# A change to a kernel

A Trainium2 kernel in raw Bass. Each change is traced through the code before it is run; then its result is given, and at the end why.

## The kernel

This version passes the check below. Parts that the changes do not touch are left out, as marked.

~~~python
from contextlib import ExitStack
import concourse.bass as bass
from concourse import mybir
F32 = mybir.dt.float32
F32R = mybir.dt.float32r
BF16 = mybir.dt.bfloat16
I32 = mybir.dt.int32
U32 = mybir.dt.uint32
ALU = mybir.AluOpType
ACT = mybir.ActivationFunctionType
AX = mybir.AxisListType
P = 128
EPS = 1e-5
MASKED = -1e30
TAKEN = -3e38
def flamingo_two_layers(nc, x, ctx_2048, ctx_t, ctx_t_rev, g_xattn, g_ffn, lora_w, lora_bt, lora_biases,
                        ssm_kernel, ssm_d, w1, w2, w3, b1, b2, b3, wg, bg, head_halves, out):
    NB, S, DM = x.shape
    assert S == P and DM == 2 * P
    NH, HD = 16, DM // 16
    G = 4
    NG = NH // G
    NR = lora_biases.shape[0]
    NRT = NR // 2
    TOP = 8
    CH = ssm_d.shape[0]
    CD = P // CH
    L = DM
    NE, _, HF = w1.shape
    KF = HF // P
    NT = (2 * NB * S - NE) // P + NE
    SCALING = 2
    OH = 32
    sorted_x = nc.dram_tensor("sorted_x", [NT * P, DM], F32, kind="Internal").ap()
    sorted_y = nc.dram_tensor("sorted_y", [NT * P, DM], F32, kind="Internal").ap()
    kernels = nc.dram_tensor("kernels", [CH, P - 1 + L], F32, kind="Internal").ap()
    with ExitStack() as ctx:
        def sb(name, shape, dt=F32):
            return ctx.enter_context(nc.sbuf_tensor(name, shape, dt))
        def sem(name):
            return ctx.enter_context(nc.semaphore(name))
        X = sb("X", [P, NB, DM])
        HN = sb("HN", [P, NB, DM])
# ... lines 44 to 52 left out
        before = sb("before", [P, P], BF16)
# ... lines 54 to 60 left out
        stats = sb("stats", [P, NB, 6])
        mv = sb("mv", [P, NB, 2])
        ve = sb("ve", [P, NB])
        rstd = sb("rstd", [P, NB])
        minus_half = sb("minus_half", [P, NB])
        zeros = sb("zeros", [P, 2048])
        gl = sb("gl", [P, NB, NE])
        gmax = sb("gmax", [P, NB])
        gsum = sb("gsum", [P, NB])
        grec = sb("grec", [P, NB])
        top8 = sb("top8", [P, NB, 8])
        tidx = sb("tidx", [P, NB, 8], U32)
        tidf = sb("tidf", [P, NB, 8])
        wtok = sb("wtok", [P, NB, 2])
        pace = sb("pace", [P, 1])
        iota8 = sb("iota8", [P, NE], I32)
        iota8f = sb("iota8f", [P, NE])
        iota_rows = sb("iota_rows", [P, NE], I32)
        iota_rowsf = sb("iota_rowsf", [P, NE])
        iotat = sb("iotat", [P, 32], I32)
        iotatf = sb("iotatf", [P, 32])
        hot = sb("hot", [P, 2, NB, NE])
        chosen = sb("chosen", [P, NB, NE], BF16)
        over = sb("over", [P, NE, NE])
        tiles_of = sb("tiles_of", [P, NE])
        tiles_to = sb("tiles_to", [P, NE])
        onesr = sb("onesr", [P, NE])
        first_slot = sb("first_slot", [P, NE])
        rank = sb("rank", [P, NB, NE])
        slotf = sb("slotf", [P, NB, NE])
        pick = sb("pick", [P, 2, NB, NE])
        slot2f = sb("slot2f", [P, 2, NB])
        slot2 = sb("slot2", [P, 2, NB], I32)
        past = sb("past", [P, NT, NE])
        etf = sb("etf", [P, NT])
        et = sb("et", [P, NT], I32)
        tiles_to_i = sb("tiles_to_i", [P, NE], I32)
        s1h = sb("s1h", [P, 2, 2, HF], F32R)
        s1l = sb("s1l", [P, 2, 2, HF], F32R)
        s3h = sb("s3h", [P, 2, KF, DM], F32R)
        s3l = sb("s3l", [P, 2, KF, DM], F32R)
        HT = sb("HT", [P, NB, 2, P])
        with ExitStack() as room:
            def sa(name, shape, dt=F32):
                return room.enter_context(nc.sbuf_tensor(name, shape, dt))
            C = sa("C", [P, NB, DM])
            ct = [sa(f"ct{p}", [P, 2, P]) for p in range(2)]
            va = [sa(f"va{p}", [P, NH, OH]) for p in range(2)]
            xn = [sa(f"xn{p}", [P, DM]) for p in range(2)]
            qh = [[sa(f"qh{p}{o}", [P, 2, P]) for o in range(2)] for p in range(2)]
            pr = [sa(f"pr{p}", [P, G, P]) for p in range(2)]
            pt = [sa(f"pt{p}", [P, G, P]) for p in range(2)]
            rsum = sa("rsum", [P, NH])
            mx = sa("mx", [P, 2, G])
            os_ = sa("os", [P, NG, P])
            on = sa("on", [P, DM])
        s2h = sb("s2h", [P, 2, KF, HF], F32R)
        s2l = sb("s2l", [P, 2, KF, HF], F32R)
        with ExitStack() as room:
            def sl(name, shape, dt=F32):
                return room.enter_context(nc.sbuf_tensor(name, shape, dt))
            LW = sl("LW", [P, 2, NRT + NR + DM])
            LB = sl("LB", [NR, DM])
            sc = sl("sc", [P, NB, NR])
            sg = sl("sg", [P, NB, NRT])
            rep = sl("rep", [P, NB, NR])
            m8 = sl("m8", [P, NB, TOP])
            s8 = sl("s8", [P, NB])
            r8 = sl("r8", [P, NB])
# ... lines 130 to 132 left out
        with ExitStack() as room:
            def sc_(name, shape, dt=F32):
                return room.enter_context(nc.sbuf_tensor(name, shape, dt))
            kp = sc_("kp", [CH, P - 1 + L])
            dcol = sc_("dcol", [CH, 1])
            CT = sc_("CT", [P, 2, NB, P])
            QT = sc_("QT", [P, 2, NB, P])
# ... lines 140 to 142 left out
            YO = sc_("YO", [P, 2, NB, P])
# ... lines 144 to 154 left out
        bank = [ctx.enter_context(nc.psum_tensor(f"bank{i}", [P, 512], F32)) for i in range(8)]
# ... lines 156 to 164 left out
        loaded_w = [sem("loaded_w1"), sem("loaded_w2"), sem("loaded_w3")]
        cleared = sem("cleared")
        consts = sem("consts")
        pool_step = sem("pool_step")
        dve_step = sem("dve_step")
# ... lines 170 to 208 left out
        slots_done = sem("slots_done")
        plan_done = sem("plan_done")
        scattered = sem("scattered")
        loaded_xg = [sem("loaded_xg0"), sem("loaded_xg1")]
# ... lines 213 to 232 left out
        split_w = [sem("split_w1"), sem("split_w2"), sem("split_w3")]
# ... lines 234 to 236 left out
        CREDIT = 8
# ... lines 238 to 243 left out
        def of(s, n):
            assert s.name in ringed
            return n + CREDIT
        def give_credit(eng, sems):
            for s in sems:
                eng.sem_inc(s, CREDIT)
        GROUPS = NB * NG
        def run_groups(eng, step):
            for t in range(-NG, NG):
                step(t, t % (2 * NG), t // NG)
            with eng.Fori(0, (NB - 2) // 2) as i:
                for q in range(NG, 3 * NG):
                    step(i * 2 * NG + q, q % (2 * NG), i * 2 + q // NG)
            for t in range(GROUPS - NG, GROUPS + NG + 1):
                step(t, t % (2 * NG), t // NG)
        def within(t, n):
            return not isinstance(t, int) or 0 <= t < n
        FULL = 1
        PAIRS = (NT - 4) // 2
        def run_steps(eng, step):
            for t in range(-4, FULL):
                step(t, t % 2, t // 2)
            with eng.Fori(0, PAIRS) as i:
                for q in range(FULL, FULL + 2):
                    step(i * 2 + q, q % 2, i + q // 2)
            for t in range(FULL + 2 * PAIRS, NT + 1):
                step(t, t % 2, t // 2)
        def exists(t):
            return not isinstance(t, int) or 0 <= t < NT
        block = ctx.enter_context(nc.Block())
        def to_all(ap, n):
            return bass.AP(ap.tensor, ap.offset, [[0, P], [1, n]])
        N_SMALL = 7
        N_CLEAR = -(-NT * DM // 2048)
        @block.sync
        def _(sp):
# ... lines 280 to 288 left out
            with sp.Fori(0, NB // 2) as i:
                for p in range(2):
                    sp.wait_ge(scores_done, of(scores_done, i * 2 * NG + (p * NG - NG)))
                    src = ctx_t[bass.ds(2 * i + p, 1), :, :].rearrange("o (c p) s -> p (o c) s", p=P)
                    sp.dma_start(ct[p][:, :, :], src).then_inc(loaded_ct[p], 16)
            sp.dma_start(LW[:, :, :], lora_w.rearrange("(c p) n -> p c n", p=P)).then_inc(loaded_lora, 16)
            for b in range(NB):
                sp.dma_start(CT[:, :, b, :], ctx_t_rev[b].rearrange("(c p) s -> p c s", p=P)).then_inc(loaded_ctx_rev, 16)
            sp.wait_ge(consts, 1)
            sp.dma_start(kp[:, P - 1:P - 1 + L], ssm_kernel).then_inc(kernel_row, 16)
            sp.dma_start(dcol[:, :], ssm_d.rearrange("(h o) -> h o", o=1)).then_inc(kernel_row, 16)
            rows = sorted_x.rearrange("(t p) d -> p t d", p=P)
            for t in range(0, NT, 2048 // DM):
                n = min(2048 // DM, NT - t)
                sp.dma_start(rows[:, t:t + n, :], zeros[:, 0:n * DM].rearrange("p (t d) -> p t d", d=DM)).then_inc(cleared, 16)
            sp.dma_start(B1[:, :], to_all(b1, NE * HF)).then_inc(loaded_bias, 16)
# ... lines 305 to 308 left out
            with sp.Fori(0, CH // 2) as i:
                for p in range(2):
                    sp.wait_ge(conv_done, of(conv_done, i * 4 + (2 * p - 2)))
                    src = bass.AP(kernels.tensor, (2 * i + p) * (P - 1 + L), [[1, P], [1, L]])
                    sp.dma_start(us[p][:, :], src).then_inc(loaded_u[p], 16)
            sp.wait_ge(scattered, 16 * 2 * NB)
            def step(t, par, half):
                if exists(t + 4):
                    sp.wait_ge(x_turned, of(x_turned, t + 3))
                    sp.dma_start(xg[par][:, :], sorted_x[bass.ts(t + 4, P), :]).then_inc(loaded_xg[par], 16)
                if exists(t - 1):
                    sp.wait_ge(y_done, of(y_done, t))
                    sp.dma_start(sorted_y[bass.ts(t - 1, P), :], yt[1 - par][:, :]).then_inc(stored_y[1 - par], 16)
            run_steps(sp, step)
            for b in range(NB):
                sp.wait_ge(final_done, of(final_done, b + 1))
                sp.dma_start(out[b], X[:, b, :]).then_inc(stored_out[b % 2], 16)
            for p in range(2):
                sp.wait_ge(stored_out[p], 16 * NB // 2)
        @block.gpsimd
        def _(pool):
            give_credit(pool, by_pool)
            n_after = [0]
            def after(ins):
                n_after[0] += 1
                ins.then_inc(pool_step, 1)
                pool.wait_ge(pool_step, n_after[0])
            pool.memset(kp[:, :], 0.0)
            pool.memset(zeros[:, :], 0.0).then_inc(consts, 1)
            pool.memset(minus_half[:, :], -0.5)
            pool.memset(onesr[:, :], 1.0)
            pool.memset(ident[:, :], 0.0)
            pool.memset(identb[:, :], 0.0)
            pool.memset(causal[:, :, :], 0.0)
            pool.memset(ones[:, :], 1.0)
            for p in range(2):
                pool.memset(va[p][:, :, HD:OH], 0.0)
            after(pool.memset(before[:, :], 1.0))
            for p in range(2):
                pool.memset(va[p][:, :, HD:HD + 1], 1.0)
            pool.affine_select(out=ident[:, :], in_=ident[:, :], compare_op=ALU.not_equal, fill=1.0, base=0,
                               pattern=[[-1, P]], channel_multiplier=1)
            pool.affine_select(out=identb[:, :], in_=identb[:, :], compare_op=ALU.not_equal, fill=1.0, base=0,
                               pattern=[[-1, P]], channel_multiplier=1)
            pool.affine_select(out=causal[:, :, :], in_=causal[:, :, :], compare_op=ALU.is_ge, fill=MASKED, base=0,
                               pattern=[[0, G], [-1, P]], channel_multiplier=1)
            pool.affine_select(out=before[:, :], in_=before[:, :], compare_op=ALU.is_gt, fill=0.0, base=0,
                               pattern=[[1, P]], channel_multiplier=-1)
            pool.iota(iota8[:, :], pattern=[[1, NE]], base=0, channel_multiplier=0)
            pool.iota(iota_rows[:, :], pattern=[[P, NE]], base=0, channel_multiplier=0)
            pool.iota(iotat[:, :], pattern=[[1, 32]], base=0, channel_multiplier=0).then_inc(consts, 1)
            for raw, w, loaded in ((raw1, w1, loaded_w[0]), (raw2, w2, loaded_w[1]), (raw3, w3, loaded_w[2])):
                pool.dma_start(raw[:, :, :], w[0].rearrange("(c p) n -> p c n", p=P)).then_inc(loaded, 16)
            norms = [0]
            def inverse_deviation():
                norms[0] += 1
                pool.wait_ge(var_done, norms[0])
                pool.tensor_tensor(rstd[:, :], ve[:, :], minus_half[:, :], ALU.pow).then_inc(rstd_done, 1)
            inverse_deviation()
            parts = ((raw1, s1h, s1l, loaded_w[0], split_w[0]), (raw2, s2h, s2l, loaded_w[1], split_w[1]),
                     (raw3, s3h, s3l, loaded_w[2], split_w[2]))
            def split(e, k):
                raw, high, low, loaded, done = parts[k]
                pool.wait_ge(loaded, (e + 1) * 16)
                pool.tensor_scalar(high[:, e % 2, :, :], raw[:, :, :], 1.0, 1.0, ALU.mult, ALU.mult).then_inc(done, 1)
                pool.wait_ge(done, 2 * e + 1)
                pool.tensor_tensor(low[:, e % 2, :, :], raw[:, :, :], high[:, e % 2, :, :].bitcast(F32),
                                   ALU.subtract).then_inc(done, 1)
                if e + 1 < NE:
                    pool.wait_ge(done, 2 * e + 2)
                    pool.dma_start(raw[:, :, :], (w1, w2, w3)[k][e + 1].rearrange("(c p) n -> p c n", p=P)).then_inc(loaded, 16)
            def values(i, p):
                pool.wait_ge(pv_done, of(pv_done, i * 2 * NG + (p * NG - NG)))
                pool.wait_ge(loaded_c, 16)
                src = C[:, bass.ds(2 * i + p, 1), :].rearrange("p o (h d) -> p (o h) d", d=HD)
                pool.tensor_copy(va[p][:, :, 0:HD], src).then_inc(va_done, 1)
            for p in range(2):
                values(0, p)
            for e in range(2):
                split(e, 0)
                split(e, 2)
            with pool.Fori(1, NB // 2) as i:
                for p in range(2):
                    values(i, p)
            inverse_deviation()
            def products(i, p):
                pool.wait_ge(conv_done, of(conv_done, i * 4 + (2 * p - 2)))
                for c in range(2):
                    kk = CT[:, c, :, bass.ds((2 * i + p) * CD, CD)]
                    o = kv[p][:, c, :, :].rearrange("p b (i j) -> p b i j", j=CD)
                    shape = [P, NB, CD, CD]
                    pool.tensor_tensor(o, kk.unsqueeze(3).broadcast_to(shape), kk.unsqueeze(2).broadcast_to(shape),
                                       ALU.mult).then_inc(kv_done, 1)
            split(0, 1)
            pool.wait_ge(loaded_ctx_rev, 16 * NB)
# ... lines 404 to 413 left out
            for b in range(NB):
                for k in range(2):
                    pool.indirect_dma_start(out=sorted_x, out_offset=bass.IndirectOffsetOnAxis(ap=slot2[:, k, b:b + 1], axis=0),
                                            in_=HN[:, b, :], in_offset=None).then_inc(scattered, 16)
            pool.wait_ge(plan_done, 1)
            for e in range(2, NE):
                last = pool.value_load(tiles_to_i[0:1, e - 2:e - 1], min_val=1, max_val=NT)
                for k, passed in enumerate((l1_done, l2_done, l3_done)):
                    pool.wait_ge(passed, of(passed, last))
                    pool.tensor_tensor(pace[:, :], onesr[:, 0:1], onesr[:, 0:1], ALU.mult)
                    split(e, k)
            for p in range(2):
                pool.wait_ge(stored_y[p], 16 * ((NT + 1 - p) // 2))
            for b in range(NB):
                pool.wait_ge(final_done, of(final_done, b - 1))
                for k in range(2):
                    pool.indirect_dma_start(out=gy[b % 2][:, k, :], out_offset=None, in_=sorted_y,
                                            in_offset=bass.IndirectOffsetOnAxis(ap=slot2[:, k, b:b + 1], axis=0)
                                            ).then_inc(gathered[b % 2], 16)
        @block.tensor
        def _(pe):
            give_credit(pe, by_pe)
            TQ, TO, SB, PTB, OB = bank[0], bank[1], bank[2:4], bank[4:6], bank[6:8]
            pe.wait_ge(consts, 2)
            def step(t, n, b):
                p, r = n // NG, n % NG
                if r == 1 and within(b + 1, NB):
                    pe.wait_ge(xn_done, of(xn_done, b + 2))
                    pe.wait_ge(qh_done, of(qh_done, b * 2 + 2))
                    for c in range(2):
                        last = pe.transpose(TQ[:, c * P:(c + 1) * P], xn[1 - p][:, c * P:(c + 1) * P], ident[:, :])
                    last.then_inc(q_turned, 1)
                if within(t, GROUPS):
                    if r == 0:
                        pe.wait_ge(loaded_ct[p], 16 * (b // 2 + 1) if isinstance(b, int) else b * 8 + (16 - 8 * p))
                        pe.wait_ge(qh_done, of(qh_done, b * 2 + 2))
                    pe.wait_ge(shifted, of(shifted, t - 1))
                    o = SB[n % 2]
                    pe.matmul(o[:, :], identb[:, :], causal[:, :, :].rearrange("p g k -> p (g k)"), start=True, stop=False,
                              skip_group_check=True)
                    for j in range(G):
                        c, odd = j // 2, j % 2
                        last = pe.matmul(o[:, j * P:(j + 1) * P], qh[p][odd][32 * r:32 * r + 32, c, :],
                                         ct[p][32 * r:32 * r + 32, c, :], start=False, stop=(j == G - 1), skip_group_check=True)
                    last.then_inc(scores_done, 1)
                if within(t - 2, GROUPS):
                    pe.wait_ge(probs_done, of(probs_done, t - 1))
                    pe.wait_ge(pt_done, of(pt_done, t - 3))
                    for j in range(G):
                        last = pe.transpose(PTB[n % 2][:, j * P:(j + 1) * P], pr[n % 2][:, j, :], ident[:, :])
                    last.then_inc(p_turned, 1)
                if within(t - 3, GROUPS):
                    m = (n - 3) % (2 * NG)
                    pm, rm = m // NG, m % NG
                    if rm == 0:
                        pe.wait_ge(va_done, of(va_done, b + 1))
                        pe.wait_ge(os_done, of(os_done, b - 1))
                    pe.wait_ge(pt_done, of(pt_done, t - 2))
                    for j in range(G):
                        h = 8 * (j // 2) + 2 * rm + j % 2
                        last = pe.matmul(OB[pm][32 * j:32 * j + 32, rm * P:(rm + 1) * P], va[pm][:, h, :], pt[m % 2][:, j, :],
                                         start=True, stop=True, skip_group_check=True)
                    last.then_inc(pv_done, 1)
                if r == 3 and within(b - 1, NB):
                    pe.wait_ge(os_done, of(os_done, b))
                    pe.wait_ge(attn_done, of(attn_done, b - 1))
                    for k in range(NG):
                        last = pe.transpose(TO[:, k * P:(k + 1) * P], os_[:, k, :], ident[:, :])
                    last.then_inc(o_turned, 1)
            run_groups(pe, step)
            pairs = [0]
            def turn_norm(banks):
                first = 2 * pairs[0]
                for b in range(NB):
                    pe.wait_ge(normed, first + b + 1)
                    if b >= 4 and b % 2 == 0:
                        pe.wait_ge(ht_done, pairs[0] - 1)
                    for c in range(2):
                        last = pe.transpose(banks[(b // 2) % 2][:, (2 * (b % 2) + c) * P:(2 * (b % 2) + c + 1) * P],
                                            HN[:, b, c * P:(c + 1) * P], ident[:, :])
                    if b % 2:
                        pairs[0] += 1
                        last.then_inc(h_turned, 1)
# ... lines 497 to 500 left out
            NW = NRT + NR
# ... lines 502 to 509 left out
            for b in range(NB):
                o = bank[4 + b // 2][:, (b % 2) * DM:(b % 2 + 1) * DM]
                for c in range(2):
                    pe.matmul(o, HT[:, b, c, :], LW[:, c, NW:NW + DM], start=(b % 2 == 0 and c == 0), stop=False,
                              skip_group_check=True)
            for b in range(NB):
# ... lines 516 to 528 left out
            YB = bank[2:6]
            with pe.Fori(0, CH // 2) as i:
                for p in range(2):
                    pe.wait_ge(loaded_u[p], i * 16 + 16)
                    for c in range(2):
# ... lines 534 to 537 left out
                        rhs = kv[p][:, :, :, :].rearrange("p c b k -> p c (b k)")
                        if c == 0:
                            last = pe.matmul(o, us[p][:, 0:P], rhs[:, 0, :], start=True, stop=True)
                        else:
                            pe.matmul(o, us[p][:, P:2 * P], rhs[:, 0, :], start=True, stop=False)
                            last = pe.matmul(o, us[p][:, 0:P], rhs[:, 1, :], start=False, stop=True)
                        last.then_inc(conv_done, 1)
            pe.wait_ge(yo_done, 1)
            for b in range(NB):
                if b >= 4:
                    pe.wait_ge(x3_done, b - 3)
                for c in range(2):
                    last = pe.transpose(bank[b % 4][:, c * P:(c + 1) * P], YO[:, c, b, :], ident[:, :])
                last.then_inc(y_turned, 1)
            turn_norm(bank[4:6])
            for b in range(NB):
                if b % 2 == 0:
                    pe.wait_ge(ht_done, 8 + b // 2 + 1)
                for c in range(2):
                    last = pe.matmul(bank[6][:, b * NE:(b + 1) * NE], HT[:, b, c, :], wg_sb[:, c, :],
                                     start=(c == 0), stop=(c == 1), skip_group_check=True)
            last.then_inc(logits_done, 1)
            pe.wait_ge(chosen_done, 1)
            pe.matmul(bank[7][:, 0:NB * NE], before[:, :], chosen[:, :, :].rearrange("p b e -> p (b e)"), start=True,
                      stop=False, skip_group_check=True)
            for b in range(NB - 1):
                for b2 in range(b + 1, NB):
                    pe.matmul(bank[7][:, b2 * NE:(b2 + 1) * NE], ones[:, :], chosen[:, b, :],
                              start=False, stop=(b == NB - 2), skip_group_check=True)
            for b in range(NB):
                last = pe.matmul(bank[4][:, 0:NE], ones[:, :], chosen[:, b, :], start=(b == 0), stop=(b == NB - 1))
            last.then_inc(counted, 1)
            pe.wait_ge(plan_done, 1)
            def expert(t):
                return pe.value_load(et[0:1, bass.ds(t, 1)], min_val=0, max_val=NE - 1)
            def layer(e, k, o, high, low, w_high, w_low, n_k, done):
                pe.wait_ge(split_w[k], e * 2 + 2)
                for j in range(n_k):
                    for m, (a, w) in enumerate(((high, w_high), (high, w_low), (low, w_high))):
                        last = pe.matmul(o, a[:, j, :], w[:, bass.ds(e % 2, 1), j, :].rearrange("p o n -> p (o n)"),
                                         start=(j == 0 and m == 0), stop=(j == n_k - 1 and m == 2))
                last.then_inc(done, 1)
            def turn(o, src, n_k, done):
                for j in range(n_k):
                    last = pe.transpose(o[:, j * P:(j + 1) * P], src[:, j * P:(j + 1) * P], ident[:, :])
                last.then_inc(done, 1)
            def step(t, par, half):
                e = {ahead: expert(t + ahead) for ahead in (-1, 1, 2) if exists(t + ahead)}
                if exists(t - 1):
                    pe.wait_ge(h2h_done, of(h2h_done, t))
                    pe.wait_ge(h2l_done, of(h2l_done, t))
                    pe.wait_ge(y_done, of(y_done, t - 1))
                    layer(e[-1], 2, bank[5][:, 0:DM], h2h, h2l, s3h, s3l, KF, l3_done)
                if exists(t + 1):
                    pe.wait_ge(g1_done, of(g1_done, t + 2))
                    pe.wait_ge(h1l_done, of(h1l_done, t + 1))
                    turn(bank[1], a1[1 - par], KF, h1_turned)
                if exists(t):
                    pe.wait_ge(g2_done, of(g2_done, t + 1))
                    pe.wait_ge(h2l_done, of(h2l_done, t))
                    turn(bank[2], a2[par], KF, h2_turned)
                if exists(t + 2):
                    pe.wait_ge(xh_done, of(xh_done, t + 3))
                    pe.wait_ge(xl_done, of(xl_done, t + 3))
                    pe.wait_ge(a1_done, of(a1_done, t + 2))
                    layer(e[2], 0, bank[3][:, :], xh[par], xl[par], s1h, s1l, 2, l1_done)
                if exists(t + 3):
                    pe.wait_ge(loaded_xg[1 - par], 16 * (half + (par + 3) // 2 + 1))
                    pe.wait_ge(xl_done, of(xl_done, t + 3))
                    turn(bank[0], xg[1 - par], 2, x_turned)
                if exists(t + 1):
                    pe.wait_ge(h1h_done, of(h1h_done, t + 2))
                    pe.wait_ge(h1l_done, of(h1l_done, t + 2))
                    pe.wait_ge(a2_done, of(a2_done, t + 1))
                    layer(e[1], 1, bank[4][:, :], h1h, h1l, s2h, s2l, KF, l2_done)
            run_steps(pe, step)
        @block.scalar
        def _(act):
            give_credit(act, by_act)
            act.wait_ge(loaded_small, 16 * N_SMALL)
            act.activation(tg[:, :], gates[:, :], ACT.Tanh).then_inc(tanh_done, 1)
            def step(t, n, b):
                p, r = n // NG, n % NG
                if within(t, GROUPS):
                    act.wait_ge(shifted, of(shifted, t + 1))
                    act.activation(pr[n % 2][:, :, :], pr[n % 2][:, :, :], ACT.Exp).then_inc(probs_done, 1)
                if r == 1 and within(b + 1, NB):
                    act.wait_ge(q_turned, of(q_turned, b + 2))
                    act.wait_ge(scores_done, of(scores_done, b * NG))
                    for odd in range(2):
                        act.activation(qh[1 - p][odd][:, :, :], bank[0][:, 0:DM].rearrange("p (c s) -> p c s", c=2), ACT.Copy,
                                       scale=halves[:, odd:odd + 1]).then_inc(qh_done, 1)
                if within(t - 2, GROUPS):
                    act.wait_ge(p_turned, of(p_turned, t - 1))
                    act.wait_ge(pv_done, of(pv_done, t - 3))
                    act.activation(pt[n % 2][:, :, :], bank[4 + n % 2][:, :].rearrange("p (g s) -> p g s", g=G),
                                   ACT.Copy).then_inc(pt_done, 1)
                if r == 2 and within(b - 1, NB):
                    act.wait_ge(pv_done, of(pv_done, b * NG))
                    act.wait_ge(o_turned, of(o_turned, b - 1))
                    act.activation(os_[:, :, :], bank[6 + (1 - p)][:, :].rearrange("p (r s) -> p r s", r=NG),
                                   ACT.Copy).then_inc(os_done, 1)
            run_groups(act, step)
            copied = [0]
            def copy_turned(banks, dst):
                for k in range(NB // 2):
                    copied[0] += 1
                    act.wait_ge(h_turned, copied[0])
                    act.activation(dst(k), banks[k % 2][:, :].rearrange("p (b c s) -> p b c s", b=2, c=2),
                                   ACT.Copy).then_inc(ht_done, 1)
# ... lines 648 to 662 left out
            def step(t, par, half):
                if exists(t):
                    act.wait_ge(a2_done, of(a2_done, t + 1))
                    act.activation(a2[par][:, :], a2[par][:, :], ACT.Gelu).then_inc(g2_done, 1)
                if exists(t + 1):
                    act.wait_ge(h1_turned, of(h1_turned, t + 2))
                    act.wait_ge(l2_done, of(l2_done, t + 1))
                    act.activation(h1h[:, :, :], bank[1][:, :].rearrange("p (k s) -> p k s", k=KF), ACT.Copy).then_inc(h1h_done, 1)
                if exists(t):
                    act.wait_ge(h2_turned, of(h2_turned, t + 1))
                    act.wait_ge(l3_done, of(l3_done, t))
                    act.activation(h2h[:, :, :], bank[2][:, :].rearrange("p (k s) -> p k s", k=KF), ACT.Copy).then_inc(h2h_done, 1)
                if exists(t + 2):
                    act.wait_ge(a1_done, of(a1_done, t + 3))
                    act.activation(a1[par][:, :], a1[par][:, :], ACT.Gelu).then_inc(g1_done, 1)
                if exists(t + 3):
                    act.wait_ge(x_turned, of(x_turned, t + 4))
                    act.wait_ge(l1_done, of(l1_done, t + 2))
                    act.activation(xh[1 - par][:, :, :], bank[0][:, 0:DM].rearrange("p (c s) -> p c s", c=2),
                                   ACT.Copy).then_inc(xh_done, 1)
            run_steps(act, step)
        @block.vector
        def _(dve):
            give_credit(dve, by_dve)
            n_after = [0]
            def after(ins):
                n_after[0] += 1
                ins.then_inc(dve_step, 1)
                dve.wait_ge(dve_step, n_after[0])
            norms = [0]
            def deviations():
                for b in range(NB):
                    ins = dve.bn_stats(stats[:, b, :], X[:, b, :])
                after(ins)
                for b in range(NB):
                    ins = dve.bn_aggr(mv[:, b, :], stats[:, b, :])
                after(ins)
                dve.tensor_scalar(ve[:, :], mv[:, :, 1], EPS, None, ALU.add).then_inc(var_done, 1)
                norms[0] += 1
                dve.wait_ge(rstd_done, norms[0])
            def norm_all():
                deviations()
                for b in range(NB):
                    dve.tensor_scalar(HN[:, b, :], X[:, b, :], mv[:, b, 0:1], rstd[:, b:b + 1], ALU.subtract,
                                      ALU.mult).then_inc(normed, 1)
            dve.wait_ge(loaded_x, 16)
            deviations()
            def step(t, n, b):
                p, r = n // NG, n % NG
                if r == 0 and within(b + 1, NB):
                    dve.wait_ge(q_turned, of(q_turned, b))
                    nb = b + 1
                    dve.tensor_scalar(xn[1 - p][:, :], X[:, bass.ds(nb, 1), :].rearrange("p o d -> p (o d)"),
                                      mv[:, bass.ds(nb, 1), 0:1].rearrange("p o d -> p (o d)"), rstd[:, bass.ds(nb, 1)],
                                      ALU.subtract, ALU.mult).then_inc(xn_done, 1)
                if within(t, GROUPS):
                    dve.wait_ge(scores_done, of(scores_done, t + 1))
                    sg_ = bank[2 + n % 2][:, :].rearrange("p (g k) -> p g k", g=G)
                    dve.tensor_reduce(mx[:, n % 2, :], sg_, AX.X, ALU.max).then_inc(max_done, 1)
                    dve.wait_ge(max_done, t + 1)
                    dve.wait_ge(p_turned, of(p_turned, t - 1))
                    dve.tensor_tensor(pr[n % 2][:, :, :], sg_, mx[:, n % 2, :].unsqueeze(2).broadcast_to([P, G, P]),
                                      ALU.subtract).then_inc(shifted, 1)
                if r == 3 and within(b - 1, NB):
                    def then(k, ins):
                        ins.then_inc(out_step, 1)
                        dve.wait_ge(out_step, (b - 1) * 4 + k)
                    dve.wait_ge(o_turned, of(o_turned, b))
                    o = bank[1][:, :].rearrange("p (r g d) -> p r g d", r=NG, g=G)
                    w = rsum[:, :].rearrange("p (r g) -> p r g", g=G)
                    then(1, dve.reciprocal(w, o[:, :, :, HD]))
                    then(2, dve.tensor_scalar(rsum[:, :], rsum[:, :], tg[:, 0:1], None, ALU.mult))
                    for c in range(2):
                        ins = dve.tensor_tensor(on[:, c * P:(c + 1) * P].rearrange("p (r o d) -> p r o d", o=2, d=HD),
                                                o[:, :, 2 * c:2 * c + 2, 0:HD],
                                                w[:, :, 2 * c:2 * c + 2].unsqueeze(3).broadcast_to([P, NG, 2, HD]), ALU.mult)
                        if c == 0:
                            ins.then_inc(out_step, 1)
                    then(4, ins)
                    xb = X[:, bass.ds(b - 1, 1), :].rearrange("p o d -> p (o d)")
                    dve.tensor_tensor(xb, on[:, :], xb, ALU.add).then_inc(attn_done, 1)
            run_groups(dve, step)
            dve.wait_ge(attn_done, of(attn_done, NB))
            norm_all()
            dve.wait_ge(sig_done, 2)
            after(dve.tensor_scalar(sg[:, :, :], sg[:, :, :], 1.0, None, ALU.add))
            after(dve.reciprocal(sg[:, :, :], sg[:, :, :]))
            shape = [P, NB, NRT, 2]
            after(dve.tensor_tensor(sc[:, :, :].rearrange("p b (n r) -> p b n r", r=2), sg[:, :, :].unsqueeze(3).broadcast_to(shape),
                                    lbias[:, :].rearrange("p (n r) -> p n r", r=2).unsqueeze(1).broadcast_to(shape), ALU.add))
            for b in range(NB):
                ins = dve.max(m8[:, b, :], sc[:, b, :])
            after(ins)
            dve.tensor_reduce(s8[:, :], m8[:, :, :], AX.X, ALU.add)
            for b in range(NB):
                ins = dve.match_replace(rep[:, b, :], m8[:, b, :], sc[:, b, :], TAKEN)
            after(ins)
            after(dve.reciprocal(r8[:, :], s8[:, :]))
            dve.tensor_scalar(r8[:, :], r8[:, :], float(TOP * SCALING), None, ALU.mult)
            after(dve.scalar_tensor_tensor(out=rep[:, :, :], in0=rep[:, :, :], scalar=TAKEN, in1=sc[:, :, :],
                                           op0=ALU.is_equal, op1=ALU.mult))
            for b in range(NB):
                mid = bank[2 + b // 4][:, (b % 4) * P + NRT:(b % 4) * P + NRT + NR]
                dve.scalar_tensor_tensor(out=mg[:, b, :], in0=rep[:, b, :], scalar=r8[:, b:b + 1], in1=mid,
                                         op0=ALU.mult, op1=ALU.mult).then_inc(gated, 1)
            for b in range(NB):
                if b % 2 == 0:
                    dve.wait_ge(ffn_done, b // 2 + 1)
                ins = dve.scalar_tensor_tensor(out=X[:, b, :], in0=bank[4 + b // 2][:, (b % 2) * DM:(b % 2 + 1) * DM],
                                               scalar=tg[:, 2:3], in1=X[:, b, :], op0=ALU.mult, op1=ALU.add)
            ins.then_inc(x2_done, 1)
            dve.wait_ge(x2_done, 1)
            norm_all()
            dve.wait_ge(kernel_row, 32)
            dve.tensor_tensor(kp[:, P - 1:P], kp[:, P - 1:P], dcol[:, :], ALU.add).then_inc(kernel_row, 1)
            dve.wait_ge(ht_done, 8)
            C_STEPS = 4
            first_step2 = n_after[0]
            with dve.Fori(0, CH // 2) as i:
                for n in range(4):
                    p, c = n // 2, n % 2
                    cols = bass.ds((2 * i + p) * CD, CD)
                    dve.wait_ge(conv_done, of(conv_done, i * 4 + (n + 1)))
                    shape = [P, NB, CD, CD]
                    zz = z[n % 2][:, :, :].rearrange("p b (i j) -> p b i j", j=CD)
                    dve.tensor_tensor(zz, bank[2 + n][:, :].rearrange("p (b i j) -> p b i j", b=NB, j=CD),
                                      QT[:, c, :, cols].unsqueeze(3).broadcast_to(shape), ALU.mult).then_inc(z_done, 1)
                    dve.wait_ge(z_done, of(z_done, i * 4 + (n + 1)))
                    dve.tensor_reduce(YO[:, c, :, cols], zz.rearrange("p b i j -> p b j i"), AX.X, ALU.add).then_inc(dve_step, 1)
            n_after[0] = first_step2 + (CH // 2) * C_STEPS
            dve.wait_ge(dve_step, n_after[0])
            dve.tensor_copy(iota8f[:, :], iota8[:, :]).then_inc(yo_done, 1)
            dve.tensor_copy(iota_rowsf[:, :], iota_rows[:, :])
            after(dve.tensor_copy(iotatf[:, :], iotat[:, :]))
            for b in range(NB):
                dve.wait_ge(y_turned, b + 1)
                ins = dve.scalar_tensor_tensor(out=X[:, b, :], in0=bank[b % 4][:, 0:DM], scalar=tg[:, 1:2], in1=X[:, b, :],
                                               op0=ALU.mult, op1=ALU.add).then_inc(x3_done, 1)
            dve.wait_ge(x3_done, NB)
            norm_all()
            dve.wait_ge(logits_done, 1)
            by_e = [P, NB, NE]
            after(dve.tensor_tensor(gl[:, :, :], bank[6][:, 0:NB * NE].rearrange("p (b e) -> p b e", e=NE),
                                    bgb[:, :].unsqueeze(1).broadcast_to(by_e), ALU.add))
            after(dve.tensor_reduce(gmax[:, :], gl[:, :, :], AX.X, ALU.max))
            dve.tensor_tensor(gl[:, :, :], gl[:, :, :], gmax[:, :].unsqueeze(2).broadcast_to(by_e), ALU.subtract).then_inc(gshift_done, 1)
            dve.wait_ge(gexp_done, 1)
            after(dve.tensor_reduce(gsum[:, :], gl[:, :, :], AX.X, ALU.add))
            after(dve.reciprocal(grec[:, :], gsum[:, :]))
            after(dve.tensor_tensor(gl[:, :, :], gl[:, :, :], grec[:, :].unsqueeze(2).broadcast_to(by_e), ALU.mult))
            for b in range(NB):
                ins = dve.max(top8[:, b, :], gl[:, b, :])
            after(ins)
            dve.tensor_scalar(wtok[:, :, :], top8[:, :, 0:2], tg[:, 3:4], None, ALU.mult)
            for b in range(NB):
                ins = dve.max_index(tidx[:, b, :], top8[:, b, :], gl[:, b, :])
            after(ins)
            after(dve.tensor_copy(tidf[:, :, :], tidx[:, :, :]))
            for k in range(2):
                ins = dve.tensor_tensor(hot[:, k, :, :], iota8f[:, :].unsqueeze(1).broadcast_to(by_e),
                                        tidf[:, :, k].unsqueeze(2).broadcast_to(by_e), ALU.is_equal)
            after(ins)
            dve.tensor_tensor(chosen[:, :, :], hot[:, 0, :, :], hot[:, 1, :, :], ALU.add).then_inc(chosen_done, 1)
            dve.wait_ge(counted, 1)
            e_by_j = [P, NE, NE]
            after(dve.tensor_tensor(over[:, :, :], bank[4][:, 0:NE].unsqueeze(2).broadcast_to(e_by_j),
                                    iota_rowsf[:, :].unsqueeze(1).broadcast_to(e_by_j), ALU.is_gt))
            after(dve.tensor_reduce(tiles_of[:, :], over[:, :, :], AX.X, ALU.add))
            after(dve.tensor_scalar(tiles_of[:, :], tiles_of[:, :], 1.0, None, ALU.max))
            after(dve.tensor_tensor_scan(tiles_to[:, :], onesr[:, :], tiles_of[:, :], 0.0, ALU.mult, ALU.add))
            after(dve.tensor_tensor(first_slot[:, :], tiles_to[:, :], tiles_of[:, :], ALU.subtract))
            after(dve.tensor_scalar(first_slot[:, :], first_slot[:, :], float(P), None, ALU.mult))
            after(dve.tensor_tensor(slotf[:, :, :], bank[7][:, 0:NB * NE].rearrange("p (b e) -> p b e", e=NE),
                                    first_slot[:, :].unsqueeze(1).broadcast_to(by_e), ALU.add))
            for k in range(2):
                ins = dve.tensor_tensor(pick[:, k, :, :], hot[:, k, :, :], slotf[:, :, :], ALU.mult)
            after(ins)
            after(dve.tensor_reduce(slot2f[:, :, :], pick[:, :, :, :], AX.X, ALU.add))
            dve.tensor_copy(slot2[:, :, :], slot2f[:, :, :]).then_inc(slots_done, 1)
            t_by_e = [P, NT, NE - 1]
            after(dve.tensor_tensor(past[:, :, 0:NE - 1], iotatf[:, 0:NT].unsqueeze(2).broadcast_to(t_by_e),
                                    tiles_to[:, 0:NE - 1].unsqueeze(1).broadcast_to(t_by_e), ALU.is_ge))
            after(dve.tensor_reduce(etf[:, :], past[:, :, 0:NE - 1], AX.X, ALU.add))
            dve.tensor_copy(tiles_to_i[:, :], tiles_to[:, :])
            dve.tensor_copy(et[:, :], etf[:, :]).then_inc(plan_done, 1)
            dve.wait_ge(plan_done, 1)
            dve.wait_ge(loaded_bias, 32)
            dve.wait_ge(loaded_b2, 16)
            def bias_at(t, table, n):
                e = dve.value_load(et[0:1, bass.ds(t, 1)], min_val=0, max_val=NE - 1)
                return table[:, bass.ds(e * n, n)]
            def low(dst, src, high_part, done):
                dve.tensor_tensor(dst, src, high_part.bitcast(F32), ALU.subtract).then_inc(done, 1)
            def step(t, par, half):
                if exists(t):
                    bias = bias_at(t, B2, HF)
                    dve.wait_ge(l2_done, of(l2_done, t + 1))
                    dve.wait_ge(h2_turned, of(h2_turned, t - 1))
                    dve.tensor_tensor(a2[par][:, :], bank[4][:, :], bias, ALU.add).then_inc(a2_done, 1)
                if exists(t - 1):
                    bias = bias_at(t - 1, B3, DM)
                    dve.wait_ge(l3_done, of(l3_done, t))
                    dve.wait_ge(stored_y[1 - par], 16 * (half + (par - 1) // 2))
                    dve.tensor_tensor(yt[1 - par][:, :], bank[5][:, 0:DM], bias, ALU.add).then_inc(y_done, 1)
                if exists(t + 1):
                    dve.wait_ge(h1h_done, of(h1h_done, t + 2))
                    dve.wait_ge(l2_done, of(l2_done, t + 1))
                    low(h1l[:, :, :], bank[1][:, :].rearrange("p (k s) -> p k s", k=KF), h1h[:, :, :], h1l_done)
                if exists(t):
                    dve.wait_ge(h2h_done, of(h2h_done, t + 1))
                    dve.wait_ge(l3_done, of(l3_done, t))
                    low(h2l[:, :, :], bank[2][:, :].rearrange("p (k s) -> p k s", k=KF), h2h[:, :, :], h2l_done)
                if exists(t + 2):
                    bias = bias_at(t + 2, B1, HF)
                    dve.wait_ge(l1_done, of(l1_done, t + 3))
                    dve.wait_ge(h1_turned, of(h1_turned, t + 1))
                    dve.tensor_tensor(a1[par][:, :], bank[3][:, :], bias, ALU.add).then_inc(a1_done, 1)
                if exists(t + 3):
                    dve.wait_ge(xh_done, of(xh_done, t + 4))
                    dve.wait_ge(l1_done, of(l1_done, t + 2))
                    low(xl[1 - par][:, :, :], bank[0][:, 0:DM].rearrange("p (c s) -> p c s", c=2), xh[1 - par][:, :, :], xl_done)
            run_steps(dve, step)
            for b in range(NB):
                dve.wait_ge(gathered[b % 2], 32 * (b // 2 + 1))
                after(dve.scalar_tensor_tensor(out=X[:, b, :], in0=gy[b % 2][:, 0, :], scalar=wtok[:, b, 0:1], in1=X[:, b, :],
                                               op0=ALU.mult, op1=ALU.add))
                dve.scalar_tensor_tensor(out=X[:, b, :], in0=gy[b % 2][:, 1, :], scalar=wtok[:, b, 1:2], in1=X[:, b, :],
                                         op0=ALU.mult, op1=ALU.add).then_inc(final_done, 1)
def kernel(**inputs):
    import numpy as np
# ... lines 893 to 925 left out
    for name, v in arrays.items():
        v = np.ascontiguousarray(v)
        feed[f"in_{name}"] = v
        args[name] = nc.dram_tensor(f"in_{name}", v.shape, mybir.dt.from_np(v.dtype), kind="ExternalInput").ap()
    result = nc.dram_tensor("result", a["x"].shape, mybir.dt.float32, kind="ExternalOutput").ap()
    flamingo_two_layers(nc, out=result, **args)
    r = run_bass_kernel_spmd(nc, [feed], core_ids=[0])
    return r.results[0]["result"]
~~~

## The check

Each version is built for the chip and then run in the instruction-level simulator with its race detector on. The run must end, and the outputs must be finite and agree with the reference within bounds. A version can fail by a data race, a semaphore race, a deadlock, NaN or inf, wrong values, a read of memory that it has not written, or a refusal by the build. The simulator fills memory that was never written with NaN and refuses most reads of bytes that still belong to an earlier tile. The race detector takes semaphore waits and drains, with what follows from them, as order. Queue order serves between TensorE's matmuls and transposes, except in the row-tile case below; on another engine it does not order a compute instruction's write after an earlier compute instruction's read, whatever the distance. It also counts as data races, when nothing orders them, two engines on one PSUM bank and 32-partition quadrant, reads included; two matmuls from different row tiles of one tiling mode into one bank and quadrant; and two Pool instructions in which different Q7 cores both read or both write the same 16 partitions, the cores being counted from each operand's start partition. A wait on an engine's compute instruction covers its earlier compute instructions. Most reads of SBUF or PSUM bytes last written under another tensor's name are refused, padding included.

## Change 1, to the kernel above

~~~diff
--- before.py
+++ after.py
@@ -91,9 +91,11 @@
         pick = sb("pick", [P, 2, NB, NE])
         slot2f = sb("slot2f", [P, 2, NB])
         slot2 = sb("slot2", [P, 2, NB], I32)
-        past = sb("past", [P, NT, NE])
-        etf = sb("etf", [P, NT])
-        et = sb("et", [P, NT], I32)
+        past = sb("past", [P, NT + 6, NE])
+        etf = sb("etf", [P, NT + 6])
+        et = sb("et", [P, NT + 6], I32)
+        step_f = sb("step_f", [P, NT + 3])
+        step_e = sb("step_e", [P, NT + 3], I32)
         tiles_to_i = sb("tiles_to_i", [P, NE], I32)
         s1h = sb("s1h", [P, 2, 2, HF], F32R)
         s1l = sb("s1l", [P, 2, 2, HF], F32R)
@@ -356,7 +358,7 @@
                                pattern=[[1, P]], channel_multiplier=-1)
             pool.iota(iota8[:, :], pattern=[[1, NE]], base=0, channel_multiplier=0)
             pool.iota(iota_rows[:, :], pattern=[[P, NE]], base=0, channel_multiplier=0)
-            pool.iota(iotat[:, :], pattern=[[1, 32]], base=0, channel_multiplier=0).then_inc(consts, 1)
+            pool.iota(iotat[:, :], pattern=[[1, 32]], base=-3, channel_multiplier=0).then_inc(consts, 1)
             for raw, w, loaded in ((raw1, w1, loaded_w[0]), (raw2, w2, loaded_w[1]), (raw3, w3, loaded_w[2])):
                 pool.dma_start(raw[:, :, :], w[0].rearrange("(c p) n -> p c n", p=P)).then_inc(loaded, 16)
             norms = [0]
@@ -568,8 +570,9 @@
                 last = pe.matmul(bank[4][:, 0:NE], ones[:, :], chosen[:, b, :], start=(b == 0), stop=(b == NB - 1))
             last.then_inc(counted, 1)
             pe.wait_ge(plan_done, 1)
-            def expert(t):
-                return pe.value_load(et[0:1, bass.ds(t, 1)], min_val=0, max_val=NE - 1)
+            def experts(t):
+                v = pe.value_load(step_e[0:1, bass.ds(t + 2, 1)], min_val=0, max_val=NE ** 3 - 1)
+                return {-1: v % NE, 1: (v // NE) % NE, 2: v // (NE * NE)}
             def layer(e, k, o, high, low, w_high, w_low, n_k, done):
                 pe.wait_ge(split_w[k], e * 2 + 2)
                 for j in range(n_k):
@@ -582,7 +585,7 @@
                     last = pe.transpose(o[:, j * P:(j + 1) * P], src[:, j * P:(j + 1) * P], ident[:, :])
                 last.then_inc(done, 1)
             def step(t, par, half):
-                e = {ahead: expert(t + ahead) for ahead in (-1, 1, 2) if exists(t + ahead)}
+                e = experts(t) if not isinstance(t, int) or t >= -2 else {}
                 if exists(t - 1):
                     pe.wait_ge(h2h_done, of(h2h_done, t))
                     pe.wait_ge(h2l_done, of(h2l_done, t))
@@ -839,17 +842,22 @@
             after(ins)
             after(dve.tensor_reduce(slot2f[:, :, :], pick[:, :, :, :], AX.X, ALU.add))
             dve.tensor_copy(slot2[:, :, :], slot2f[:, :, :]).then_inc(slots_done, 1)
-            t_by_e = [P, NT, NE - 1]
-            after(dve.tensor_tensor(past[:, :, 0:NE - 1], iotatf[:, 0:NT].unsqueeze(2).broadcast_to(t_by_e),
+            t_by_e = [P, NT + 6, NE - 1]
+            after(dve.tensor_tensor(past[:, :, 0:NE - 1], iotatf[:, 0:NT + 6].unsqueeze(2).broadcast_to(t_by_e),
                                     tiles_to[:, 0:NE - 1].unsqueeze(1).broadcast_to(t_by_e), ALU.is_ge))
             after(dve.tensor_reduce(etf[:, :], past[:, :, 0:NE - 1], AX.X, ALU.add))
             dve.tensor_copy(tiles_to_i[:, :], tiles_to[:, :])
-            dve.tensor_copy(et[:, :], etf[:, :]).then_inc(plan_done, 1)
+            dve.tensor_copy(et[:, :], etf[:, :])
+            after(dve.scalar_tensor_tensor(out=step_f[:, :], in0=etf[:, 3:NT + 6], scalar=float(NE), in1=etf[:, 2:NT + 5],
+                                           op0=ALU.mult, op1=ALU.add))
+            after(dve.scalar_tensor_tensor(out=step_f[:, :], in0=step_f[:, :], scalar=float(NE), in1=etf[:, 0:NT + 3],
+                                           op0=ALU.mult, op1=ALU.add))
+            dve.tensor_copy(step_e[:, :], step_f[:, :]).then_inc(plan_done, 1)
             dve.wait_ge(plan_done, 1)
             dve.wait_ge(loaded_bias, 32)
             dve.wait_ge(loaded_b2, 16)
             def bias_at(t, table, n):
-                e = dve.value_load(et[0:1, bass.ds(t, 1)], min_val=0, max_val=NE - 1)
+                e = dve.value_load(et[0:1, bass.ds(t + 3, 1)], min_val=0, max_val=NE - 1)
                 return table[:, bass.ds(e * n, n)]
             def low(dst, src, high_part, done):
                 dve.tensor_tensor(dst, src, high_part.bitcast(F32), ALU.subtract).then_inc(done, 1)
~~~

### Trace

1. The hunks in order:
- Hunk 1: `past`, `etf` and `et` grow from NT to NT + 6 entries. `step_f` (F32) and `step_e` (I32) are new, NT + 3 entries each.
- Hunk 2: the `iotat` base goes from 0 to -3.
- Hunk 3: `expert(t)` on TensorE becomes `experts(t)`, one load from `step_e[0:1, t + 2]`, decoded with `%` and `//`.
- Hunk 4: the step makes one call when `t >= -2` or `t` is a loop value, and takes `{}` otherwise.
- Hunk 5: the Vector plan is computed over NT + 6 entries. Two `scalar_tensor_tensor` and a copy are added, and `plan_done` moves to the last copy. `bias_at` reads `et` at `t + 3`.

2. Sizes. The matmul result of `kv`, read as 512 columns of a bank under `"p (b i j)"`, fits NB = 8 with CD = 8, so CH = 16. The name `iota8` with NE columns and the maximum taken over `gl[:, b, :]` point to NE = 8. The shape comes from `w1`, which is not printed. Then NT = (2048 - 8) // 128 + 8 = 15 + 8 = 23 and NT + 6 = 29. Does `iotatf[:, 0:NT + 6]` stay inside 32 columns? 29 ≤ 32, so the slice is in bounds. New bytes per partition are 6·8·4 + 24 + 24 + 104 + 104 = 448. The total cannot be formed because allocations are left out, but the growth is small. The allocations shift together, so the overlap of rooms keeps its shape.

3. The shifted iota. `iotat[j] = j - 3` in I32, copied to `iotatf` as float and followed by `after`. The compare `iotatf[j] >= tiles_to[e]` over seven experts gives `etf[j]` = expert of tile j - 3. For j = 0, 1, 2 the left side is -3, -2, -1. Every `tiles_to` is at least 1 because `tiles_of` is raised by `ALU.max` with 1.0, so those entries are 0. For j = 28 the tile number is 25 and the count cannot exceed 7. All 29 entries are written and lie in 0..7. The printed code reads `iotatf` nowhere else. Lines 404 to 413 and 648 to 662 are left out and cannot be inspected.

4. Does the bias still take the right expert? `bias_at(t, ...)` reads `et[t + 3]`, which is expert(t). For t = 0 it is index 3, and for t = 22 it is index 25 of 29. The three callers pass t, t - 1 and t + 2, each under `exists`, so the tile number is 0..22 in the unrolled steps. In the loop, PAIRS = (23 - 4) // 2 = 9 and t runs 1..18, so t + 2 reaches 20 and t - 1 starts at 0. No index leaves the table.

5. The packing. With s as the column: first pass `step_f[s] = etf[s+3]*8 + etf[s+2]`, second pass `step_f[s] = step_f[s]*8 + etf[s]`. The slices `3:NT+6`, `2:NT+5` and `0:NT+3` are 26 long each, matching `step_f`. TensorE reads s = t + 2. Then `etf[s+3]` is entry t + 5, expert(t + 2). `etf[s+2]` is entry t + 4, expert(t + 1). `etf[s]` is entry t + 2, expert(t - 1). These match the three keys 2, 1 and -1.

6. Decoding. v = 64·E(t+2) + 8·E(t+1) + E(t-1). `v % 8` gives E(t-1), `(v // 8) % 8` gives E(t+1), `v // 64` gives E(t+2). Example with E = 3, 2, 1: v = 192 + 16 + 1 = 209; 209 % 8 = 1, 26 % 8 = 2, 209 // 64 = 3. The greatest v is 448 + 56 + 7 = 511 = `NE ** 3 - 1`, so `max_val` holds. The Trainium skill's VectorE page says integers are exact only below 2^24 in the FP32 datapath, and 511 is far below; the copy to I32 is of an exact integer.

7. The TensorE steps by hand.
- t = -4 and -3: `e = {}`. At -3, t + 2 = -1, t + 1 = -2 and t - 1 = -4 do not exist; only `exists(t + 3)` holds, and `turn` needs no expert.
- t = -2: column 0, v = 64·E(0) + 0. Only `e[2]` is used, for layer 0 of tile 0.
- t = -1: column 1 holds `etf[4]`, `etf[3]`, `etf[1]`, that is E(1), E(0) and 0. `e[2]` and `e[1]` serve tiles 1 and 0.
- t = 10 in the loop: column 12 gives E(12), E(11), E(9).
- t = 23, the last of `range(19, 24)`: column 25, the last of 26. Only `e[-1]` is used: `etf[25]` = E(22).
Every key used is present and each column is inside.

8. Are the decoded expressions usable where they go? `layer` uses `e * 2 + 2` as a wait value and `bass.ds(e % 2, 1)` as an index. The unchanged kernel already used a loaded value with `%`, `*` and `+` there. `//` on a loaded value is new in the printed code. The attention step writes `b * 8 + (16 - 8 * p)` for a loop value instead of dividing, which leaves a doubt. Both divisors are powers of two and v is nonnegative, so the quotient is well defined; expressions are lowered to register operations. The Trainium skill does not say whether the builder takes it. The bounds of `(v // 8) % 8` and `v // 64` are 0..7, and `% 2` stays inside the pair of slots. This remains the one builder risk. Register load is one loaded value and three decoded ones, against three loaded values before.

9. Same-engine hazards in the plan. The skill's VectorE page warns that a same-engine read after write needs a wait even with the drain. `etf` comes from a reduce inside `after`, so `et` and the first packing read it after a wait. The first packing is inside `after`, so the second reads finished `step_f`. The second is inside `after` too, so `step_e` copies finished data. The in-place second packing reads and writes identical elements. All operands are SBUF tensors starting at partition 0, so no quadrant pair differs.

10. Does moving `plan_done` leave `et` or `tiles_to_i` unsignalled? Both copies precede the instruction carrying `.then_inc(plan_done, 1)` on the same engine, and a wait on an engine's compute instruction covers its earlier compute instructions. `dve.wait_ge(plan_done, 1)` precedes every `bias_at`, `pe.wait_ge(plan_done, 1)` precedes every `experts`, and `pool.wait_ge(plan_done, 1)` precedes the `tiles_to_i` loads. `plan_done` still rises once. The two extra `after` calls add 2 to `n_after` and 2 increments to `dve_step`, so the final `after` calls stay aligned; the fixed `first_step2` arithmetic is earlier.

11. Progress. The waits on `split_w` keep the values E·2 + 2 for the same tiles, and Pool's pacing by `tiles_to_i` is untouched, so no new cycle appears. PSUM use is unchanged.

12. Weighing. No printed line yields a wrong index, an unordered access or an unwritten read. The riskiest new access is TensorE's load of `step_e[0:1, t + 2]`, closed by `dve.tensor_copy(step_e[:, :], step_f[:, :]).then_inc(plan_done, 1)` with `pe.wait_ge(plan_done, 1)` and by column 25 being the last of 26. What remains is refusal of the `//` expression, or an NE other than 8. The forecast is a pass.

Verdict before the run: it passes the check (chance of passing: 85 in 100).

### Result

The version passed the check.

## Why change 1 passed

A near version failed with a data race:

~~~text
RaceCondition: Single-core race (core 0)
READ(s1h) without proper synchronization with prior op WRITE(s1h) which is Pool instruction #108, but this READ is only synchronized with Pool instructions through #90.
Prior Instruction I-471 :  PL TensorScalarPtr wait:S[loaded_w1]>=48 out=[dt.float32r@s1h_set:[[2048, 128], [1, 1024]]] in=[dt.float32@raw1_set:[[1024, 128], [1, 1024]], 1, 1] op0=AluOpType.mult reverse0=False op1=AluOpType.mult reverse1=False apply_transpose=False is_tensor_scalar_addr=False is_scalar_tensor_tensor=False is_tensor_tensor_scan=False negate_second_output=False  update:S[split_w1]++1
[cut]
~~~

From that version to this one (the hunks that bear on the fault; 2 others are left out):

~~~diff
--- before.py
+++ after.py
@@ -569,6 +571,7 @@
             last.then_inc(counted, 1)
             pe.wait_ge(plan_done, 1)
-            def expert(t):
-                return pe.value_load(et[0:1, bass.ds(t, 1)], min_val=0, max_val=NE - 1)
+            def experts(t):
+                v = pe.value_load(step_e[0:1, bass.ds(t + 2, 1)], min_val=0, max_val=NE ** 3 - 1)
+                return {-1: v % NE, 1: (v // NE) % NE, 2: v // (NE * NE)}
             def layer(e, k, o, high, low, w_high, w_low, n_k, done):
                 pe.wait_ge(split_w[k], e * 2 + 2)
@@ -583,5 +586,5 @@
                 last.then_inc(done, 1)
             def step(t, par, half):
-                e1_ = [expert(t + ahead) for ahead in (-1, 1, 2) if exists(t + ahead) and (ahead==-1 or isinstance(t,int))][:1]; e1_= e1_[0] if e1_ else 0; e = {-1:e1_,1:e1_,2:e1_}
+                e = experts(t) if not isinstance(t, int) or t >= -2 else {}
                 if exists(t - 1):
                     pe.wait_ge(h2h_done, of(h2h_done, t))
@@ -840,15 +843,20 @@
             after(dve.tensor_reduce(slot2f[:, :, :], pick[:, :, :, :], AX.X, ALU.add))
             dve.tensor_copy(slot2[:, :, :], slot2f[:, :, :]).then_inc(slots_done, 1)
-            t_by_e = [P, NT, NE - 1]
-            after(dve.tensor_tensor(past[:, :, 0:NE - 1], iotatf[:, 0:NT].unsqueeze(2).broadcast_to(t_by_e),
+            t_by_e = [P, NT + 6, NE - 1]
+            after(dve.tensor_tensor(past[:, :, 0:NE - 1], iotatf[:, 0:NT + 6].unsqueeze(2).broadcast_to(t_by_e),
                                     tiles_to[:, 0:NE - 1].unsqueeze(1).broadcast_to(t_by_e), ALU.is_ge))
             after(dve.tensor_reduce(etf[:, :], past[:, :, 0:NE - 1], AX.X, ALU.add))
             dve.tensor_copy(tiles_to_i[:, :], tiles_to[:, :])
-            dve.tensor_copy(et[:, :], etf[:, :]).then_inc(plan_done, 1)
+            dve.tensor_copy(et[:, :], etf[:, :])
+            after(dve.scalar_tensor_tensor(out=step_f[:, :], in0=etf[:, 3:NT + 6], scalar=float(NE), in1=etf[:, 2:NT + 5],
+                                           op0=ALU.mult, op1=ALU.add))
+            after(dve.scalar_tensor_tensor(out=step_f[:, :], in0=step_f[:, :], scalar=float(NE), in1=etf[:, 0:NT + 3],
+                                           op0=ALU.mult, op1=ALU.add))
+            dve.tensor_copy(step_e[:, :], step_f[:, :]).then_inc(plan_done, 1)
             dve.wait_ge(plan_done, 1)
             dve.wait_ge(loaded_bias, 32)
             dve.wait_ge(loaded_b2, 16)
             def bias_at(t, table, n):
-                e = dve.value_load(et[0:1, bass.ds(t, 1)], min_val=0, max_val=NE - 1)
+                e = dve.value_load(et[0:1, bass.ds(t + 3, 1)], min_val=0, max_val=NE - 1)
                 return table[:, bass.ds(e * n, n)]
             def low(dst, src, high_part, done):
~~~

The easiest break is a wrong expert number on TensorE, because that number sets both the buffer and the wait. `layer` waits with `pe.wait_ge(split_w[k], e * 2 + 2)` and reads slot `e % 2`.

The near version replaced the three numbers by one: `e = {-1:e1_,1:e1_,2:e1_}`. In the loop this is the expert of tile t - 1, yet layer 0 works on tile t + 2. Pool refills a slot once `passed` reaches `tiles_to_i` of expert e - 2, that is, once that expert's tiles are done in that layer. Near an expert boundary the stale number 0 asks only for `split_w` of 2 and reads slot 0, which Pool may be rewriting for expert 2.

The message fits. The write waits `S[loaded_w1]>=48`, which is (2 + 1)·16, so it is the high half of expert 2 in slot 0, and the read of `s1h` is ordered only through Pool instruction #90. The reading matmul is not printed; it is likely a layer 0 one.

Here `return {-1: v % NE, 1: (v // NE) % NE, 2: v // (NE * NE)}` recovers each tile's own expert. The packed columns are `etf[s+3]`, `etf[s+2]` and `etf[s]`, read at s = t + 2, and the -3 iota base makes `etf[j]` the expert of tile j - 3. The rule comes from the code and the message.

The trace in hindsight. The forecast was right. Steps 5 and 6 decided it, tying the three digits to tiles t + 2, t + 1 and t - 1, and step 11 tied them to the `split_w` waits, though without saying that a wrong digit would race with Pool's refill. Recounted: 23 + 6 = 29 entries, 26 packed columns, greatest value 511, last column 25, 448 new bytes. NE = 8 in step 2 was inferred, since the shape of `w1` is not printed. Step 3 noted left-out lines that might read `iotatf`. The pass settles the doubt in step 8: the builder takes `//` on a loaded value, and it computes rightly in the simulator. A run on a chip is not run.

To carry over. When several loaded indices are packed into one value, check that each decoded digit belongs to the tile whose layer uses it, because the same index here sets both the semaphore wait and the weight slot that Pool refills.
